# A change to a kernel

A Trainium2 kernel in raw Bass. Each change is traced through the code before it is run; then its result is given, and at the end why.

## The inputs

The reference program's inputs, by name, type and shape:

~~~text
L0_attn_hidden_states: float32 [16, 512, 128]
L0_attn_Wq: float32 [128, 128]
L0_attn_bq: float32 [128]
L0_attn_Wk: float32 [128, 128]
L0_attn_bk: float32 [128]
L0_attn_Wv: float32 [128, 128]
L0_attn_bv: float32 [128]
L0_attn_Wo: float32 [128, 128]
L0_attn_bo: float32 [128]
L0_attn_rel_emb: float32 [257, 8]
L0_attn_M: float32 [16, 8, 8]
L0_attn_z: float32 [16, 8]
L0_attn_gate_alpha: float32 []
L0_ffn_router_DE: float32 [128, 8]
L0_ffn_w_in_shared_FD: float32 [256, 128]
L0_ffn_w_out_shared_DF: float32 [128, 256]
L0_ffn_w_swiglu_FD: float32 [256, 128]
L0_ffn_w_in_eDF: float32 [8, 128, 256]
L0_ffn_w_swiglu_eDF: float32 [8, 128, 256]
L0_ffn_w_out_eFD: float32 [8, 256, 128]
~~~

## The kernel

This version passes the check below. Parts that the changes do not touch are left out, as marked.

~~~python
from contextlib import ExitStack
import concourse.bass as bass
from concourse import mybir
P = 128
F32, F32R, BF16, U32, I32 = mybir.dt.float32, mybir.dt.float32r, mybir.dt.bfloat16, mybir.dt.uint32, mybir.dt.int32
ALU, ACT, AX = mybir.AluOpType, mybir.ActivationFunctionType, mybir.AxisListType
EPS = 1e-5
ROWS_AT_ONCE = 512
GROUP_TILES = (10, 6)
EARLY_TILES = 6
class Ring:
    def __init__(self, sem, per):
        self.sem, self.per = sem, per
# ... lines 14 to 29 left out
def mean_and_variance(dve, STATS, work, done):
    D = P
    dve.tensor_tensor(work[0], STATS[:, :, 1:2], STATS[:, :, 4:5], ALU.add).then_inc(done.sem, 1)
    dve.tensor_tensor(work[1], STATS[:, :, 1:2], STATS[:, :, 4:5], ALU.subtract).then_inc(done.sem, 1)
    dve.tensor_tensor(work[5], STATS[:, :, 2:3], STATS[:, :, 5:6], ALU.add).then_inc(done.sem, 1)
    dve.wait_ge(done.sem, 1)
    dve.tensor_scalar(work[2], work[0], 0.5, None, ALU.mult).then_inc(done.sem, 1)
    dve.wait_ge(done.sem, 2)
    dve.tensor_scalar(work[3], work[1], 0.5, None, ALU.mult).then_inc(done.sem, 1)
    dve.wait_ge(done.sem, 5)
    dve.tensor_tensor(work[4], work[3], work[3], ALU.mult).then_inc(done.sem, 1)
    dve.wait_ge(done.sem, 6)
    dve.scalar_tensor_tensor(out=work[6], in0=work[5], scalar=1.0 / D, in1=work[4], op0=ALU.mult, op1=ALU.add).then_inc(done.sem, 1)
    dve.wait_ge(done.sem, 7)
def ffn_phase(nc, io, X, STATS, tag, store, rows, first, meanwhile=None):
    D, E, F = P, io["router"].shape[1], io["w_in"].shape[2]
    C = F // P
    T = 4
    W = ROWS_AT_ONCE
    NA = X.shape[1] // T
    PAIR = 2
    CUT = GROUP_TILES[0]
    GROUPS = ((0, CUT), (CUT, NA))
    TILES = tuple(2 * (hi - lo) + E - 1 for lo, hi in GROUPS)
    JOBS = NA + sum(TILES)
    CAPS = tuple((hi - lo) * W + W for lo, hi in GROUPS)
# ... lines 56 to 62 stand in the diff
    ALL = PAIR * T
    KMAX = max(hi - lo for lo, hi in GROUPS)
    def is_a(n):
        return n < NA
    def group_of(n):
        return 0 if n < FIRST_B[1] else 1
    def b_of(n):
        return n - NA
    with ExitStack() as ctx, ExitStack() as phase:
        def sb(name, shape, dt=F32):
            return ctx.enter_context(nc.sbuf_tensor(f"{tag}_{name}", shape, dt))
        def ps(name, shape, dt=F32):
            return ctx.enter_context(nc.psum_tensor(f"{tag}_{name}", shape, dt))
        signals = []
        def signal(name):
            signals.append(ctx.enter_context(nc.semaphore(f"{tag}_{name}")))
            return signals[-1]
        raw = sb("raw", [P, RAW, F])
        w_shared = sb("w_shared", [P, 6, F], F32R)
        w_expert = sb("w_expert", [P, RW, 6, F], F32R)
        router32, router = sb("router32", [P, E]), sb("router", [P, 2, E], F32R)
        ident = rows.ident
        ranks = sb("ranks", [P, PAIR * T, E])
        order32, order = sb("order32", [P, 2, P]), sb("order", [P, 2, P], BF16)
        bases = sb("bases", [P, 2, E])
        steps = sb("steps", [P, E, KMAX])
        upto = sb("upto", [P, E, E])
        places = sb("places", [P, max(TILES)])
        starts = sb("starts", [P, max(TILES)])
        rstd, std = sb("rstd", [P, NA * T, 1]), sb("std", [P, NA * T, 1])
# ... lines 93 to 102 stand in the diff
        oT, y = sb("oT", [P, W]), sb("y", [P, 2, T, D])
        zg = sb("zg", [P, RZ, 2, T, D])
        scores, rest = sb("scores", [P, PAIR * T, E]), sb("rest", [P, PAIR * T, E])
        tied, lead = sb("tied", [P, PAIR * T, E]), sb("lead", [P, PAIR * T, 1])
        top = sb("top", [P, 2, 2, PAIR * T, 1])
# ... lines 108 to 112 left out
        row32 = sb("row32", [P, NA // PAIR, 2 * PAIR * T, 1])
# ... lines 114 to 117 left out
        over = sb("over", [P, E, KMAX])
        chunks, ends = sb("chunks", [P, E, 1]), sb("ends", [P, E, 1])
        summed = sb("summed", [P, E, E])
        passed = sb("passed", [P, max(TILES), E])
        skip = sb("skip", [P, E])
        jumped = sb("jumped", [P, max(TILES), E])
        which, where = sb("which", [P, max(TILES), 1]), sb("where", [P, max(TILES), 1])
        which_i, where_i = sb("which_i", [P, 2, max(TILES)], I32), sb("where_i", [P, 2, max(TILES)], I32)
        filled_i = sb("filled_i", [P, 2, E], I32)
        ps_x, ps_mid, ps_gate = ps("ps_x", [P, W]), ps("ps_mid", [P, 2, W]), ps("ps_gate", [P, 2, W])
        ps_out, ps_back, ps_route = ps("ps_out", [P, W]), ps("ps_back", [P, W]), ps("ps_route", [P, W])
        router_in, const_in, shared_in = signal("router_in"), signal("const_in"), signal("shared_in")
        raw_in = [signal(f"raw_in{k}") for k in range(RAW)]
        raw_hi, raw_lo = signal("raw_hi"), signal("raw_lo")
        kept = signal("kept")
        consts, stats_done, sqrt_done, rstd_done = (signal(x) for x in ("consts", "stats_done", "sqrt_done", "rstd_done"))
        xn_done, turned, xhi_done, xlo_done = (signal(x) for x in ("xn_done", "turned", "xhi_done", "xlo_done"))
        score_done, part_taken, scored, chain, tanh_done, gate_done = (
            signal(x) for x in ("score_done", "part_taken", "scored", "chain", "tanh_done", "gate_done"))
        rank_done, ranked, row_step, index_done = (signal(x) for x in ("rank_done", "ranked", "row_step", "index_done"))
        map_step, map_done, home_done, cleared = (signal(x) for x in ("map_step", "map_done", "home_done", "cleared"))
        scaled = signal("scaled")
        sent = rows.sent
        weights_in = [signal(f"weights_in{k}") for k in range(RW)]
        rows_in = [signal(f"rows_in{k}") for k in range(RG)]
        mid_done, silu_done, h_done, hhi_done, hlo_done, out_done = (
# ... lines 144 to 150 stand in the diff
            piece = (lambda x: w_shared[:, x, :]) if is_a(n) else (lambda x: w_expert[:, n % RW, x, :])
            return lambda a: piece(2 * part + a)[:, c * P:(c + 1) * P]
# ... lines 153 to 158 stand in the diff
        LATE = [t for t in range(HERE) if t not in [gathered_at(n) for n in range(JOBS)]]
        def sent_by(t):
# ... lines 161 to 179 stand in the diff
                            sp.dma_start(rows.x[g][at:at + W].rearrange("(p c) d -> p c d", p=P), zero[:]).then_inc(cleared, 16)
            def clear_after(g, e):
                at = sp.value_load(filled_i[0:1, g, e:e + 1], min_val=0, max_val=(E - 1) * CAPS[g] + CAPS[g] - W)
                sp.dma_start(rows.x[g][bass.ds(at, W)].rearrange("(p c) d -> p c d", p=P), zero[:]).then_inc(cleared, 16)
            def load_expert(n):
                g, m = group_of(n), n - FIRST_B[group_of(n)]
                if m == 0:
                    sp.wait_ge(cleared, 16 * (E * (g + 1) + 2 * (E - 1) * first))
                    last = GROUPS[g][1] - 1
                    for t in (last - 1, last):
                        sp.wait_ge(sent[t % RX], sent_by(t))
                at = sp.value_load(where_i[0:1, g, m:m + 1], min_val=0, max_val=E * CAPS[g] + (E - 2) * W)
# ... lines 192 to 197 stand in the diff
                elif first:
                    sp.wait_ge(kept, 16 * E)
                sp.dma_start(w_expert[:, n % RW].bitcast(F32),
                             rows.w[bass.ds(which_e, 1)].rearrange("a p x f -> p (a x) f")).then_inc(weights_in[n % RW], 16)
            def store_rows(n):
# ... lines 203 to 208 stand in the diff
            sp.dma_start(router32[:], io["router"]).then_inc(router_in, 16)
            if not first:
                sp.dma_start(w_shared[:].bitcast(F32), rows.w[E]).then_inc(shared_in, 16)
                constants_in()
            if first:
                shared = (io["w_in_s"], io["w_gate_s"], io["w_out_s"].rearrange("(c p) d -> p c d", p=P))
                for i, src in enumerate(shared):
                    to = raw[:, i, :].rearrange("p (c d) -> p c d", c=C) if i == 2 else raw[:, i, :]
                    sp.dma_start(to, src).then_inc(raw_in[i], 16)
                for i in range(PIECES):
# ... lines 219 to 224 left out
                    src = (io["w_in"][e], io["w_gate"][e], io["w_out"][e].rearrange("(c p) d -> p c d", p=P))[part]
                    to = raw[:, k, :].rearrange("p (c d) -> p c d", c=C) if part == 2 else raw[:, k, :]
                    sp.dma_start(to, src).then_inc(raw_in[k], 16)
                    if part == 2 and e > 1:
                        keep = e - 2
                        sp.wait_ge(raw_lo, 3 + 3 * keep + 3)
                        sp.dma_start(rows.w[keep], w_expert[:, keep % RW].bitcast(F32)).then_inc(kept, 16)
                for keep in (E - 2, E - 1):
                    sp.wait_ge(raw_lo, 3 + 3 * keep + 3)
                    sp.dma_start(rows.w[keep], w_expert[:, keep % RW].bitcast(F32)).then_inc(kept, 16)
# ... lines 235 to 238 left out
                clear_after(0, e)
            for n in range(NA - 2, JOBS + 4):
                if NA + 5 <= n < NA + 5 + E:
                    if n == NA + 5:
                        sp.wait_ge(map_done, 4)
# ... lines 244 to 256 stand in the diff
        @block.tensor
        def _(pe):
            def product(out, lhs, rhs, start, stop):
                for i, (a, b) in enumerate(((0, 0), (0, 1), (1, 0))):
                    ins = pe.matmul(out, lhs(a), rhs(b), start=start and i == 0, stop=stop and i == 2)
                return ins
            def turn_in(n):
                if is_a(n):
                    pe.wait_ge(xn_done, n + 1)
                    src = xn[:, n % RN]
                else:
                    pe.wait_ge(rows_in[n % RG], 16 * rows_loads(n))
                    src = xg[:, n % RG]
# ... lines 270 to 276 stand in the diff
                if n > 0:
                    pe.wait_ge(scored, n)
                if n % 2 == 1 and n >= 3:
                    pe.wait_ge(ranked, (n - 1) // 2)
                parts = router[:].rearrange("p a e -> p (a e)")
                for t in range(T):
                    for i, x in enumerate((xT_hi, xT_lo)):
                        ins = pe.matmul(ps_route[:, t * 2 * E:(t + 1) * 2 * E], x[:, n % 2, t * P:(t + 1) * P], parts,
                                        start=(t == 0 and i == 0), stop=(t == T - 1 and i == 1), skip_group_check=True)
                ins.then_inc(score_done, 1)
# ... lines 287 to 293 stand in the diff
                          skip_group_check=True)
                for t in range(ALL):
                    later = ALL - t
                    ins = pe.matmul(ps_route[:, (t + 1) * E:(ALL + 1) * E].rearrange("p (s e) -> p s e", s=later), order[:, 1, :],
                                    sel[:, t:t + 1, :].broadcast_to([P, later, E]), start=False, stop=(t == ALL - 1),
                                    skip_group_check=True)
                ins.then_inc(rank_done, 1)
            def unit(n, c):
                u = 2 * n + c
                if c == 0:
                    pe.wait_ge(xlo_done, n + 1)
                    if n == 0:
                        if first:
# ... lines 307 to 309 left out
                    elif not is_a(n):
                        pe.wait_ge(weights_in[n % RW], 16 * (b_of(n) // RW + 1))
                if u >= 2:
                    pe.wait_ge(h_done, u - 1)
                for part, dst in ((0, ps_mid), (1, ps_gate)):
                    ins = product(dst[:, u % 2, :], weight_of(n, part, c), lambda b: (xT_hi, xT_lo)[b][:, n % 2, :], True, True)
                ins.then_inc(mid_done, 1)
# ... lines 317 to 324 left out
            def turn_out(m):
# ... lines 326 to 328 left out
                elif m > 0:
                    pe.wait_ge(y_done, b_of(m - 1) + 1)
                for t in range(T):
                    ins = pe.transpose(ps_back[:, t * P:(t + 1) * P], oT[:, t * P:(t + 1) * P], ident[:])
                ins.then_inc(out_turned, 1)
            turn_in(0)
            pe.wait_ge(consts, 3)
# ... lines 336 to 351 left out
        def _(act):
            def x_high(n):
# ... lines 354 to 356 left out
                act.copy(xT_hi[:, n % 2, :], ps_x[:]).then_inc(xhi_done, 1)
            def h_high(u):
# ... lines 359 to 361 left out
                act.copy(h_hi[:, u % RH, :], h[:, u % RH, :]).then_inc(hhi_done, 1)
            def leave(m):
# ... lines 364 to 366 left out
                act.copy(oT[:], ps_out[:]).then_inc(oT_done, 1)
            def weight_high(i):
                k = i % RAW
                part = i % 3
                to = w_shared[:, 2 * part, :] if i < 3 else w_expert[:, (i // 3 - 1) % RW, 2 * part, :]
                act.wait_ge(raw_in[k], 16 * (i // RAW + 1))
                if i >= 3 and i // 3 - 1 >= RW:
                    act.wait_ge(kept, 16 * (i // 3 - 1 - RW + 1))
                act.activation(to, raw[:, k, :], ACT.Copy, scale=0.5 if part == 2 else 1.0).then_inc(raw_hi, 1)
# ... lines 376 to 382 stand in the diff
                if k == 0:
# ... lines 384 to 391 stand in the diff
            act.activation(warm[:], eps[:], ACT.Sqrt)
            act.wait_ge(stats_done, 7)
            act.activation(std[:], var, ACT.Sqrt, bias=eps[:, 0:1]).then_inc(sqrt_done, 1)
            if first:
                for i in range(3):
                    weight_high(i)
            x_high(0)
            for n in range(JOBS + 4):
                for c in range(C):
                    u = 2 * n + c
                    if c == 1 and 0 <= n - 2 < JOBS:
                        leave(n - 2)
                    if n < JOBS:
# ... lines 405 to 408 left out
                    if 0 <= u - 1 < C * JOBS:
                        h_high(u - 1)
                    if c == 0 and n + 1 < JOBS:
# ... lines 412 to 420 left out
                    if 0 <= n - 3 < NA:
# ... lines 422 to 426 left out
        def _(pool):
            def scatter(t):
                q, g = t // PAIR, 0 if t < CUT else 1
                pool.wait_ge(index_done, q + 1)
                for k in range(2):
                    pool.wait_ge(scaled, 2 * t + k + 1)
                    for s in range(T):
                        pool.indirect_dma_start(rows.x[g], bass.IndirectOffsetOnAxis(index[:, q, k, t % PAIR * T + s, :], 0),
                                                xe[:, t % RX, k, s, :], None).then_inc(sent[t % RX], 16)
            def gather(t):
                q, g = t // PAIR, 0 if t < CUT else 1
                pool.wait_ge(home_done, g + 1)
                if t >= RZ:
                    pool.wait_ge(z_added, t - RZ + 1)
                for k in range(2):
# ... lines 442 to 455 stand in the diff
                if n >= RN:
                    dve.wait_ge(turned, n - RN + 1)
                    dve.wait_ge(scaled, 2 * (n - RN) + 2)
                for t in range(T):
                    r = n * T + t
                    ins = dve.tensor_scalar(xn[:, n % RN, t, :], X[:, r, :], mean[:, r, :], rstd[:, r, :],
                                            ALU.subtract, ALU.mult)
                ins.then_inc(xn_done, 1)
            def x_low(n):
# ... lines 465 to 470 stand in the diff
                if half == 0 and q > 0:
                    dve.wait_ge(chain, 12 * (q - 1) + 6)
                part = ps_route[:, 0:MIXED].rearrange("p (t a e) -> p t a e", t=T, a=2)
                to = scores[:, half * T:(half + 1) * T, :]
                dve.tensor_copy(to, part[:, :, 0, :]).then_inc(part_taken, 1)
                dve.wait_ge(part_taken, n + 1)
                dve.tensor_tensor(to, to, part[:, :, 1, :], ALU.add).then_inc(scored, 1)
            def choose(q, k):
                left = (scores, rest)[k]
                wide = [P, PAIR * T, E]
                done = 12 * q + 6 * k
# ... lines 482 to 487 left out
                dve.wait_ge(chain, done + 1)
                dve.tensor_tensor(pick[:, q % 2, k], left[:], top[:, q % 2, k].broadcast_to(wide), ALU.is_equal).then_inc(chain, 1)
                dve.wait_ge(chain, done + 2)
                dve.tensor_tensor(tied[:], pick[:, q % 2, k], ranks[:], ALU.mult).then_inc(chain, 1)
                dve.wait_ge(chain, done + 3)
                dve.tensor_reduce(lead[:], tied[:], AX.X, ALU.max).then_inc(chain, 1)
                dve.wait_ge(chain, done + 4)
                dve.tensor_tensor(pick[:, q % 2, k], ranks[:], lead[:].broadcast_to(wide), ALU.is_equal).then_inc(chain, 1)
                dve.wait_ge(chain, done + 5)
                if k == 0:
                    dve.scalar_tensor_tensor(out=rest[:], in0=pick[:, q % 2, 0], scalar=-3e38, in1=scores[:],
                                             op0=ALU.mult, op1=ALU.add).then_inc(chain, 1)
                    dve.wait_ge(chain, done + 6)
                else:
                    if q >= 2:
                        dve.wait_ge(rank_done, q - 1)
                    dve.tensor_tensor(chosen[:, q % 2], pick[:, q % 2, 0], pick[:, q % 2, 1], ALU.add).then_inc(chain, 1)
            def gates(q):
# ... lines 506 to 508 left out
                dve.tensor_scalar(gate[:, q % 2], tanh[:], 0.5, 0.5, ALU.mult, ALU.add).then_inc(gate_done, 1)
            def number(q):
                g = 0 if 2 * q < CUT else 1
                head = 2 * q in (0, CUT)
# ... lines 513 to 516 left out
                dve.tensor_tensor(row[:], ps_route[:, 0:ALL * E].rearrange("p (t e) -> p t e", t=ALL),
                                  before.rearrange("p (t e) -> p t e", t=1).broadcast_to([P, ALL, E]), ALU.add).then_inc(row_step, 1)
                dve.tensor_tensor(count[:, (q + 1) % 2, :], ps_route[:, ALL * E:(ALL + 1) * E], before, ALU.add).then_inc(ranked, 1)
                dve.wait_ge(row_step, 3 * q + 1)
                dve.tensor_tensor(rowed[:], pick[:, q % 2], row[:].rearrange("p (k t) e -> p k t e", k=1).broadcast_to([P, 2, ALL, E]),
                                  ALU.mult).then_inc(row_step, 1)
                dve.wait_ge(row_step, 3 * q + 2)
                dve.tensor_reduce(row32[:, q], rowed[:].rearrange("p k t e -> p (k t) e"), AX.X, ALU.add).then_inc(row_step, 1)
                dve.wait_ge(row_step, 3 * q + 3)
                dve.tensor_copy(index[:, q].rearrange("p k t a -> p (k t) a"), row32[:, q]).then_inc(index_done, 1)
                dve.wait_ge(index_done, q + 1)
            def make_map(g):
# ... lines 529 to 535 stand in the diff
                dve.tensor_copy(filled_i[:, g, :], total).then_inc(map_step, 1)
                dve.wait_ge(map_step, done + 2)
                dve.tensor_tensor(over[:, :, 0:K], filled[:].broadcast_to([P, E, K]), steps_g, ALU.is_gt).then_inc(map_step, 1)
                dve.wait_ge(map_step, done + 3)
                dve.tensor_reduce(chunks[:], over[:, :, 0:K], AX.X, ALU.add).then_inc(map_step, 1)
                dve.wait_ge(map_step, done + 4)
                dve.tensor_tensor(summed[:], upto[:], chunks[:].rearrange("p e a -> p a e").broadcast_to([P, E, E]), ALU.mult).then_inc(map_step, 1)
                dve.tensor_scalar(skip[:], chunks[:].rearrange("p e a -> p (e a)"), -float(W), float(CAPS[g]), ALU.mult, ALU.add).then_inc(map_step, 1)
                dve.wait_ge(map_step, done + 6)
                dve.tensor_reduce(ends[:], summed[:], AX.X, ALU.add).then_inc(map_step, 1)
                dve.wait_ge(map_step, done + 7)
                wide = [P, M, E]
                dve.tensor_tensor(passed[:, 0:M, :], ends[:].rearrange("p e a -> p a e").broadcast_to(wide),
                                  places[:, 0:M].rearrange("p (m a) -> p m a", a=1).broadcast_to(wide), ALU.is_le).then_inc(map_step, 1)
                dve.wait_ge(map_step, done + 8)
                dve.tensor_reduce(which[:, 0:M, :], passed[:, 0:M, :], AX.X, ALU.add).then_inc(map_step, 1)
                dve.tensor_tensor(jumped[:, 0:M, :], passed[:, 0:M, :],
                                  skip[:].rearrange("p (a e) -> p a e", a=1).broadcast_to(wide), ALU.mult).then_inc(map_step, 1)
                dve.wait_ge(map_step, done + 10)
                dve.tensor_copy(which_i[:, g, 0:M], which[:, 0:M, :].rearrange("p m a -> p (m a)")).then_inc(map_done, 1)
# ... lines 556 to 561 stand in the diff
                wide = [P, L, E - 1]
                dve.tensor_tensor(past[:, 0:L, :], drawn.broadcast_to(wide),
                                  bases[:, g, 1:E].rearrange("p (a e) -> p a e", a=1).broadcast_to(wide), ALU.is_ge).then_inc(map_step, 1)
                dve.wait_ge(map_step, done + 12)
                dve.tensor_tensor(past[:, 0:L, :], past[:, 0:L, :],
                                  skip[:, 0:E - 1].rearrange("p (a e) -> p a e", a=1).broadcast_to(wide), ALU.mult).then_inc(map_step, 1)
                dve.wait_ge(map_step, done + 13)
                dve.tensor_reduce(moved[:, 0:L, :], past[:, 0:L, :], AX.X, ALU.add).then_inc(map_step, 1)
                dve.wait_ge(map_step, done + 14)
                dve.tensor_tensor(home[:, pairs].rearrange("p q k t a -> p (q k t) a"), drawn, moved[:, 0:L, :],
# ... lines 572 to 579 left out
            def add_shared(m):
                dve.wait_ge(out_turned, m + 1)
                tile = X[:, m * T:(m + 1) * T, :].rearrange("p t d -> p (t d)")
                dve.tensor_tensor(tile, ps_back[:], tile, ALU.add).then_inc(added, 1)
            def add_routed(t):
                tile = X[:, t * T:(t + 1) * T, :]
                dve.wait_ge(z_in[t % RZ], got_by(t))
                dve.wait_ge(added, t + 1)
                dve.tensor_tensor(tile, tile, zg[:, t % RZ, 0], ALU.add).then_inc(z_step, 1)
                dve.wait_ge(z_step, t + 1)
                dve.tensor_tensor(tile, tile, zg[:, t % RZ, 1], ALU.add).then_inc(z_added, 1)
                if store is None:
                    dve.wait_ge(z_added, t + 1)
                    for s in range(T):
                        dve.bn_stats(STATS[:, t * T + s, :], X[:, t * T + s, :])
            def weight_low(i):
# ... lines 596 to 599 left out
                dve.scalar_tensor_tensor(out=to[:, 2 * part + 1, :], in0=raw[:, k, :], scalar=0.5 if part == 2 else 1.0,
                                         in1=to[:, 2 * part, :].bitcast(F32), op0=ALU.mult, op1=ALU.subtract).then_inc(raw_lo, 1)
            dve.memset(eps[:], EPS)
            dve.memset(zero[:], 0.0).then_inc(consts, 1)
# ... lines 604 to 609 left out
            dve.tensor_copy(router[:, 0, :], router32[:]).then_inc(consts, 1)
            dve.wait_ge(consts, 2)
            dve.tensor_tensor(router[:, 1, :], router32[:], router[:, 0, :].bitcast(F32), ALU.subtract).then_inc(consts, 1)
            if first:
# ... lines 614 to 617 left out
            for n in range(JOBS + 4):
                for c in range(C):
                    u = 2 * n + c
                    if c == 0 and n % 2 == 1 and 3 <= n <= NA + 1:
                        number((n - 3) // 2)
                    if n < JOBS:
# ... lines 624 to 626 left out
                            dve.wait_ge(hlo_done, u - RH + 1)
                        dve.tensor_tensor(h[:, u % RH, :], silu[:, u % RH, :], ps_gate[:, u % 2, :], ALU.mult).then_inc(h_done, 1)
                    if c == 1 and is_a(n + 2):
                        normalise(n + 2)
                    if c == 0 and n % 2 == 1 and 3 <= n <= NA + 1:
# ... lines 632 to 643 stand in the diff
                    if c == 1 and is_a(n) and n % 2 == 1:
                        choose(n // 2, 0)
                    if c == 0 and n % 2 == 0 and 2 <= n <= NA:
                        choose((n - 2) // 2, 1)
                    if c == 1:
                        for i in pieces_at(n):
                            weight_low(i + 3)
                        for g in range(2):
                            if n == GROUPS[g][1] + 2:
                                make_map(g)
                        if meanwhile is not None and n >= NA + 4:
                            meanwhile(dve, n - NA - 4)
                        if gathered_at(n) is not None:
                            add_routed(gathered_at(n))
            for t in LATE:
                add_routed(t)
        phase.close()
        if first:
            clear(nc, signals)
def attention_phase(nc, io, X, STATS, tables, rows):
    D = X.shape[2]
    H, HD = io["head_of"].shape[1], io["M"].shape[1]
    Q = X.shape[1]
    QPB = 4
    S = QPB * P
    B = Q // QPB
    HG = 4
# ... lines 671 to 674 left out
    HALF = 2 * P
    PER = 2 * SETS
    ITEMS = B * PER
    BAND = 2 * P
    PAD = 31
    WIDE = BAND + PAD
# ... lines 681 to 703 left out
    with ExitStack() as ctx:
        def sb(name, shape, dt=F32):
            return ctx.enter_context(nc.sbuf_tensor(f"at_{name}", shape, dt))
        def ps(name, shape, dt=F32):
            return ctx.enter_context(nc.psum_tensor(f"at_{name}", shape, dt))
        def ring(name, per):
            return Ring(ctx.enter_context(nc.semaphore(f"at_{name}")), per)
        ident, wq, wk, wv, wo, bq, bk, bv, bo, rs, mz, gate = (
# ... lines 712 to 718 left out
        xn, xT = sb("xn", [P, QPB, D]), sb("xT", [P, S])
# ... lines 720 to 725 left out
        src = sb("src", [P, 2, HG, WIDE])
# ... lines 727 to 767 left out
        y_prod, y_done = ring("y_prod", 1), ring("y_done", 1)
# ... lines 769 to 805 left out
        def _(pe):
# ... lines 807 to 820 left out
            def add_turned(c, k):
                kp, hp = k // 2, k % 2
                for i in range(2):
                    for n in range(2):
                        kb = 2 * kp + n
                        for l in range(2):
# ... lines 827 to 829 left out
                            ins = pe.matmul(ps_t[:, i, HALF * n + P * l:HALF * n + P * (l + 1)],
# ... lines 831 to 844 left out
            def band_product(c, k):
# ... lines 846 to 852 left out
                for i in range(2):
                    rows = slice(32 * (2 * hp + i), 32 * (2 * hp + i) + ROW)
                    ins = pe.matmul(ps_r[:, i, 0:BAND], qs[rows, r, s, rows_of(c, l)], rs[rows, :], start=True, stop=True)
                ins.then_inc(qr_done.sem, 1)
            def values(c, kb):
# ... lines 858 to 864 left out
                for g in range(HG):
                    at = (HG * s + g) * (HD + 1)
                    ins = pe.matmul(ps_v[32 * g:32 * g + 32, 0:HALF], v[:, r, kb, at:at + 32],
# ... lines 868 to 897 left out
            def turn_x(c):
# ... lines 899 to 901 left out
                for t in range(QPB):
                    ins = pe.transpose(misc[:, t * P:(t + 1) * P], xn[:, t, :], ident[:])
                ins.then_inc(xT_turned.sem, 1)
            def project(c, k):
# ... lines 906 to 918 left out
                elif place == PROJECT_V:
# ... lines 920 to 923 left out
                    for t in range(QPB):
                        ins = pe.matmul(misc[:, t * P:(t + 1) * P], xT[:, t * P:(t + 1) * P], wv[:], start=True, stop=True)
                    ins.then_inc(v_proj.sem, 1)
            def leave(c, k):
                b, r, place = leaving(c), 1 - par_of(c), (c % PER, k)
                if place in TURN_OUT:
# ... lines 930 to 938 left out
                    for s in range(SETS):
                        ins = pe.transpose(misc[:, s * P:(s + 1) * P], oc[:, p, s, :], ident[:])
                    ins.then_inc(o_turned.sem, 1)
                elif place in GLOBAL:
# ... lines 943 to 951 left out
                    for t in range(2):
                        i0 = (2 * n + t) * P
                        ins = pe.matmul(misc[:, t * (D + H):(t + 1) * (D + H)], sigma[:, r, i0:i0 + P], mz[:],
                                        start=True, stop=True)
                    ins.then_inc(g_prod.sem, 1)
                elif place == TURN_MIXED:
                    pe.wait_ge(mixed_done.sem, mixed_done.at(b, 1))
                    maximum_left(c)
                    for t in range(QPB):
                        ins = pe.transpose(misc[:, t * P:(t + 1) * P], glob[:, t, :], ident[:])
                    ins.then_inc(mixed_turned.sem, 1)
                elif place == PROJECT_OUT:
                    pe.wait_ge(mixedT_done.sem, mixedT_done.at(b, 1))
                    for t in range(QPB):
                        ins = pe.matmul(misc[:, t * P:(t + 1) * P], mixedT[:, t * P:(t + 1) * P], wo[:], start=True, stop=True)
# ... lines 967 to 1063 left out
        def _(pool):
# ... lines 1065 to 1113 left out
            def gather(p):
                t, s, k = EARLY_TILES + p // (2 * QPB), p % (2 * QPB) // 2, p % 2
                z = rows.z[0 if t < GROUP_TILES[0] else 1]
                late_added.wait(pool, p - RL, 1)
                pool.indirect_dma_start(late[:, p % RL, :], None, z,
                                        bass.IndirectOffsetOnAxis(rows.home[:, t // 2, k, t % 2 * QPB + s, :], 0)).then_inc(rows.late[p % RL], 16)
            def normalise(b):
# ... lines 1121 to 1127 left out
                for t in range(QPB):
                    row = b * QPB + t
                    ins = pool.tensor_scalar(xn[:, t, :], X[:, row, :], mean[:, row, :], rstd[:, row, :],
# ... lines 1131 to 1158 left out
        def _(sp):
            def fetch_rel(c, l):
# ... lines 1161 to 1169 left out
                for g in range(4):
                    first = P - 1 - 32 * g if qb == 0 else 0
                    last = BAND - 1 - 32 * g if qb == QPB - 1 else WIDE
# ... lines 1173 to 1227 left out
        def _(dve):
# ... lines 1229 to 1258 left out
            def normalise_first():
                for t in range(QPB):
                    ins = dve.tensor_scalar(xn[:, t, :], X[:, t, :], mean[:, t, :], rstd[:, t, :], ALU.subtract, ALU.mult)
# ... lines 1262 to 1289 left out
            def leave(c, k):
# ... lines 1291 to 1325 left out
                elif place in STATS_OUT:
                    if place == STATS_OUT[0]:
                        dve.wait_ge(y_done.sem, y_done.at(b, 1))
# ... lines 1329 to 1332 left out
            def add_late(p):
# ... lines 1334 to 1337 left out
                dve.tensor_tensor(X[:, row, :], X[:, row, :], late[:, p % RL, :], ALU.add).then_inc(late_added.sem, 1)
# ... lines 1339 to 1373 left out
def attention_tables(nc, ctx, io):
    D, H = io["x"].shape[2], io["head_of"].shape[1]
    def sb(name, shape, dt=F32):
        return ctx.enter_context(nc.sbuf_tensor(f"tab_{name}", shape, dt))
    tables = Buffers()
    tables.ident = sb("ident", [P, P])
# ... lines 1380 to 1386 left out
def table_scratch(nc, ctx, io):
    NREL = io["rel"].shape[1]
    def sb(name, shape, dt=F32):
        return ctx.enter_context(nc.sbuf_tensor(f"scr_{name}", shape, dt))
    def signal(name):
        return ctx.enter_context(nc.semaphore(f"scr_{name}"))
# ... lines 1393 to 1404 left out
        signal(x) for x in ("scaled", "split_rel", "picked", "gated"))
    return scratch
def table_steps(dve, io, tables, scratch, u):
    mz, bk, wk, gate, rs = tables.mz, tables.bk, tables.wk, tables.gate, tables.rs
    H, HD = io["head_of"].shape[1], io["M"].shape[1]
    D, SCALE = io["x"].shape[2], float(HD) ** -0.5
    NREL = io["rel"].shape[1]
    if u == 0:
        dve.tensor_scalar(wk[:], wk[:], SCALE, None, ALU.mult)
        dve.tensor_tensor(bk[:], bk[:], scratch.rel_left[:], ALU.add).then_inc(scratch.scaled, 1)
        dve.tensor_scalar(scratch.near[:], scratch.rel[:, 1:NREL], scratch.rel[:, 0:1], SCALE, ALU.subtract,
                          ALU.mult).then_inc(scratch.split_rel, 1)
# ... lines 1417 to 1425 left out
    elif u == 3:
        dve.wait_ge(scratch.split_rel, 3)
        dve.tensor_scalar(scratch.chosen[:], scratch.near_lo[:].bitcast(F32), scratch.part_of[:, 1:2], None,
                          ALU.mult).then_inc(scratch.picked, 1)
# ... lines 1430 to 1433 left out
    elif u == 5:
        dve.tensor_scalar(scratch.gate1[:], gate[:, 1:2], 1.0, None, ALU.add).then_inc(scratch.gated, 1)
# ... lines 1436 to 1438 left out
        dve.tensor_scalar(gate[:, 3:4], gate[:, 2:3], -1.0, 1.0, ALU.mult, ALU.add).then_inc(scratch.gated, 1)
    elif u == 6:
# ... lines 1441 to 1443 left out
        dve.tensor_scalar(scratch.m_gated[:], scratch.m_sb[:], gate[:, 3:4], None, ALU.mult).then_inc(scratch.gated, 1)
# ... lines 1445 to 1450 left out
def load_phase(nc, io, X, STATS, tables, scratch):
# ... lines 1452 to 1454 left out
    with ExitStack() as ctx, ExitStack() as phase:
        signals = []
        def signal(name):
            signals.append(ctx.enter_context(nc.semaphore(f"load_{name}")))
            return signals[-1]
        x_in = [signal(f"x_in{k}") for k in range(PIECES)]
        const_in = signal("const_in")
# ... lines 1462 to 1473 left out
        def _(act):
            for to, src in loads:
                act.dma_start(to, src).then_inc(const_in, 16)
            act.wait_ge(const_in, 16 * len(loads))
# ... lines 1478 to 1486 left out
def row_buffers(nc, ctx, io, ident):
    E, F, D = io["router"].shape[1], io["w_in"].shape[2], P
    def dram(name, shape):
        return nc.dram_tensor(name, shape, F32, kind="Internal").ap()
    rows = Buffers()
    rows.ident = ident
    rows.w = dram("rows_w", [E + 1, P, 6, F])
# ... lines 1494 to 1501 stand in the diff
    rows.z_in = [ctx.enter_context(nc.semaphore(f"z_in{k}")) for k in range(3)]
    rows.late = [ctx.enter_context(nc.semaphore(f"late{k}")) for k in range(4)]
    rows.stored = ctx.enter_context(nc.semaphore("stored"))
    return rows
def macaron_layer(nc, io, out):
    D = io["x"].shape[2]
    ROWS = io["x"].shape[1]
    with ExitStack() as ctx:
        X = ctx.enter_context(nc.sbuf_tensor("X", [P, ROWS, D], F32))
        STATS = ctx.enter_context(nc.sbuf_tensor("STATS", [P, ROWS, 6], F32))
        tables = attention_tables(nc, ctx, io)
        rows = row_buffers(nc, ctx, io, tables.ident)
# ... lines 1514 to 1519 left out
def _shape_constants(rows):
    import numpy as _np
    head_of = _np.kron(_np.eye(16), _np.ones((8, 1))).astype(_np.float32)[rows]
    part_of = _np.zeros((32, 4, 2), _np.float32)
    part_of[:, 0, 0] = part_of[:, 2, 0] = part_of[:, 1, 1] = 1.0
    part_of = part_of.reshape(128, 2)
    return {"head_of": head_of, "part_of": part_of}
def _row_constants():
    import numpy as _np
# ... lines 1529 to 1539 stand in the diff
    import numpy as _np
    import concourse.bacc as _bacc
    from concourse import mybir as _mybir
    from concourse.bass_utils import run_bass_kernel_spmd as _run
    nc = _bacc.Bacc("TRN2", target_bir_lowering=False, num_devices=1)
    x = _np.asarray(inputs["L0_attn_hidden_states"])
    f, a = "L0_ffn_", "L0_attn_"
    p = _np.arange(128)
    rows = (4 * (p % 4) + p // 32) * 8 + p % 32 // 4
    rel = _np.asarray(inputs[a + "rel_emb"])
    host = {
        "x": x.reshape(-1, 128, x.shape[-1]),
# ... lines 1552 to 1555 left out
        "w_in_s": _np.asarray(inputs[f + "w_in_shared_FD"]).T,
        "w_gate_s": _np.asarray(inputs[f + "w_swiglu_FD"]).T,
        "w_out_s": _np.asarray(inputs[f + "w_out_shared_DF"]).T,
        "ident": _np.eye(128, dtype=_np.float32),
        "wq": _np.asarray(inputs[a + "Wq"]).T[:, rows],
# ... lines 1561 to 1574 left out
        "ranks": _np.tile(_np.arange(8, 0, -1, dtype=_np.float32), (128, 8, 1)),
    }
    arrays, io = {}, {}
    for name, a in host.items():
        a = _np.ascontiguousarray(a)
        arrays["in_" + name] = a
        io[name] = nc.dram_tensor("in_" + name, a.shape, _mybir.dt.from_np(a.dtype), kind="ExternalInput").ap()
# ... lines 1582 to 1588 left out
~~~

## The check

Each version is built for the chip and then run in the instruction-level simulator with its race detector on. The run must end, and the outputs must be finite and agree with the reference within bounds. A version can fail by a data race, a semaphore race, a deadlock, NaN or inf, wrong values, a read of memory that it has not written, or a refusal by the build. The simulator fills memory that was never written with NaN and refuses most reads of bytes that still belong to an earlier tile.

## Change 1, to the kernel above

~~~diff
--- before.py
+++ after.py
@@ -56,7 +56,9 @@
     FIRST_B = (NA, NA + TILES[0])
     LAG = 3
     RH = 6
-    RN, RG, RW, RX, RZ = 6, 3, 4, len(rows.sent), len(rows.z_in)
+    RN, RG, RW, RX, RZ, RI = 6, 3, 4, len(rows.sent), len(rows.z_in), 8
+    TOKENS = NA * W
+    MAP_STEPS = 14 if first else 11
     RAW = 8
     PIECES = 3 * E
     MIXED = T * (2 * E)
@@ -93,10 +95,12 @@
         eps, warm = sb("eps", [P, 1]), sb("warm", [P, 1])
         moments = sb("moments", [P, 7, NA * T, 1])
         mean, var = moments[:, 2], moments[:, 6]
-        zero = sb("zero", [P, T, D])
+        zero = sb("zero", [P, T, D + 1])
+        ids = sb("ids", [P, NA + 1, 2, T])
         xn = sb("xn", [P, RN, T, D])
-        xe = sb("xe", [P, RX, 2, T, D])
-        xg = sb("xg", [P, RG, T, D])
+        xe = sb("xe", [P, RX, 2, T, D + 1])
+        xg = sb("xg", [P, RG, T, D + 1])
+        row_ids = sb("row_ids", [P, RI, T, 1], U32)
         xT_hi, xT_lo = sb("xT_hi", [P, 2, W], F32R), sb("xT_lo", [P, 2, W], F32R)
         silu, h = sb("silu", [P, RH, W]), sb("h", [P, RH, W])
         h_hi, h_lo = sb("h_hi", [P, RH, W], F32R), sb("h_lo", [P, RH, W], F32R)
@@ -144,7 +148,8 @@
             signal(x) for x in ("mid_done", "silu_done", "h_done", "hhi_done", "hlo_done", "out_done"))
         oT_done, out_turned, added, y_done = (signal(x) for x in ("oT_done", "out_turned", "added", "y_done"))
         z_out = [signal(f"z_out{k}") for k in range(2)]
-        z_in = rows.z_in
+        z_in = rows.z_in if first else [signal(f"z_back{k}") for k in range(RZ)]
+        ids_done = signal("ids_done")
         z_step, z_added, stored = signal("z_step"), signal("z_added"), rows.stored
         block = phase.enter_context(nc.Block())
         def weight_of(n, part, c):
@@ -153,6 +158,9 @@
         def pieces_at(n):
             return [i for i in (2 * n - 2, 2 * n - 1) if first and 0 <= i < PIECES]
         def gathered_at(n):
+            if not first:
+                t = n - FIRST_B[1] - 7
+                return t if n < JOBS and GROUPS[0][0] <= t < GROUPS[0][1] else None
             t = (n - FIRST_B[1] - 7) // 2
             return t if n < JOBS and (n - FIRST_B[1] - 7) % 2 == 0 and GROUPS[0][0] <= t < GROUPS[0][1] else None
         HERE = EARLY_TILES if first else NA
@@ -161,19 +169,20 @@
             earlier = 0 if first else len(range(t % RX, NA, RX))
             return 16 * 2 * T * (earlier + t // RX + 1)
         def got_by(t):
-            earlier = 0 if first else len(range(t % RZ, EARLY_TILES, RZ))
-            return 16 * 2 * T * (earlier + t // RZ + 1)
+            return 16 * 2 * (T if first else 1) * (t // RZ + 1)
+        def z_written(n):
+            return 16 * (1 if first else T) * (b_of(n) // 2 + 1)
         def rows_loads(n):
             return len([k for k in range(NA, n + 1) if k % RG == n % RG])
         @block.sync
         def _(sp):
             def constants_in():
                 for to, name in ((ranks, "ranks"), (order32, "order"), (bases, "bases"), (steps, "steps"), (upto, "upto"),
-                                 (places, "places"), (starts, "starts")):
+                                 (places, "places"), (starts, "starts"), (ids, "ids")):
                     sp.dma_start(to[:], io[name]).then_inc(const_in, 16)
             def clear_spare():
                 if first:
-                    sp.wait_ge(consts, 1)
+                    sp.wait_ge(consts, 4)
                     for g in range(2):
                         for s in range(E - 1):
                             at = E * CAPS[g] + s * W
@@ -192,6 +201,8 @@
                 which_e = sp.value_load(which_i[0:1, g, m:m + 1], min_val=0, max_val=E)
                 if b_of(n) >= RG:
                     sp.wait_ge(turned, n - RG + 1)
+                    if not first:
+                        sp.wait_ge(ids_done, b_of(n - RG) + 1)
                 sp.dma_start(xg[:, n % RG], rows.x[g][bass.ds(at, W)].rearrange("(p c) d -> p c d", p=P)).then_inc(rows_in[n % RG], 16)
                 if b_of(n) >= RW:
                     sp.wait_ge(out_done, 2 * (n - RW) + 2)
@@ -203,6 +214,15 @@
                 g, m = group_of(n), n - FIRST_B[group_of(n)]
                 sp.wait_ge(y_done, b_of(n) + 1)
                 sp.dma_start(rows.z[g][m * W:(m + 1) * W].rearrange("(p c) d -> p c d", p=P), y[:, n % 2]).then_inc(z_out[n % 2], 16)
+            def load_back(t):
+                last = FIRST_B[0 if t < CUT else 1] + TILES[0 if t < CUT else 1] - 1
+                for n in (last - 1, last):
+                    sp.wait_ge(z_out[n % 2], z_written(n))
+                if t >= RZ:
+                    sp.wait_ge(z_added, t - RZ + 1)
+                for k in range(2):
+                    at = k * TOKENS + t * W
+                    sp.dma_start(zg[:, t % RZ, k], rows.t[at:at + W].rearrange("(p c) d -> p c d", p=P)).then_inc(z_in[t % RZ], 16)
             def store_result(t):
                 sp.wait_ge(z_added, t + 1)
                 sp.dma_start(store[:, t * T:(t + 1) * T, :], X[:, t * T:(t + 1) * T, :]).then_inc(stored, 16)
@@ -244,13 +264,19 @@
                     clear_after(1, n - NA - 5)
                 if NA <= n + 2 < JOBS:
                     load_expert(n + 2)
-                if NA <= n - 4 < JOBS:
+                if first and NA <= n - 4 < JOBS:
                     store_rows(n - 4)
+                if not first and gathered_at(n + 1) is not None:
+                    load_back(gathered_at(n + 1))
                 if store is not None and gathered_at(n - 1) is not None:
                     store_result(gathered_at(n - 1))
             if store is not None:
-                for t in LATE:
+                for t in LATE[:RZ]:
+                    load_back(t)
+                for i, t in enumerate(LATE):
                     store_result(t)
+                    if i + RZ < len(LATE):
+                        load_back(LATE[i + RZ])
                 sp.wait_ge(stored, 16 * NA)
             if first:
                 sp.wait_ge(shared_in, 16)
@@ -270,7 +296,7 @@
                 if n >= 1:
                     pe.wait_ge(xlo_done, n)
                 for t in range(T):
-                    ins = pe.transpose(ps_x[:, t * P:(t + 1) * P], src[:, t, :], ident[:])
+                    ins = pe.transpose(ps_x[:, t * P:(t + 1) * P], src[:, t, 0:D], ident[:])
                 ins.then_inc(turned, 1)
             def score(n):
                 pe.wait_ge(xlo_done, n + 1)
@@ -287,7 +313,7 @@
             def rank(q):
                 pe.wait_ge(chain, 12 * q + 12)
                 if q == 0:
-                    pe.wait_ge(consts, 4)
+                    pe.wait_ge(consts, 5)
                 pe.wait_ge(scored, min(2 * q + 3, NA))
                 sel = chosen[:, q % 2]
                 pe.matmul(ps_route[:, 0:ALL * E], order[:, 0, :], sel.rearrange("p t e -> p (t e)"), start=True, stop=False,
@@ -376,7 +402,7 @@
             def rows_out(m):
                 act.wait_ge(out_turned, m + 1)
                 if b_of(m) >= 2:
-                    act.wait_ge(z_out[m % 2], 16 * (b_of(m) // 2))
+                    act.wait_ge(z_out[m % 2], z_written(m - 2))
                 act.copy(y[:, m % 2].rearrange("p t d -> p (t d)"), ps_back[:]).then_inc(y_done, 1)
             def scale(t, k):
                 q = t // PAIR
@@ -384,8 +410,11 @@
                     act.wait_ge(gate_done, q + 1)
                     if t >= RX:
                         act.wait_ge(sent[t % RX], sent_by(t - RX))
+                    if t == 0:
+                        act.wait_ge(const_in, 16 * 8)
+                    act.copy(xe[:, t % RX, :, :, D:D + 1].rearrange("p k s a -> p k (s a)"), ids[:, t])
                 for s in range(T):
-                    ins = act.activation(xe[:, t % RX, k, s, :], xn[:, t % RN, s, :], ACT.Copy,
+                    ins = act.activation(xe[:, t % RX, k, s, 0:D], xn[:, t % RN, s, :], ACT.Copy,
                                          scale=gate[:, q % 2, k, t % PAIR * T + s, :])
                 ins.then_inc(scaled, 1)
             act.wait_ge(consts, 1)
@@ -442,14 +471,24 @@
                     for s in range(T):
                         pool.indirect_dma_start(zg[:, t % RZ, k, s, :], None, rows.z[g],
                                                 bass.IndirectOffsetOnAxis(home[:, q, k, t % PAIR * T + s, :], 0)).then_inc(z_in[t % RZ], 16)
+            def scatter_out(n):
+                pool.wait_ge(y_done, b_of(n) + 1)
+                pool.wait_ge(ids_done, b_of(n) + 1)
+                for c in range(T):
+                    pool.indirect_dma_start(rows.t, bass.IndirectOffsetOnAxis(row_ids[:, n % RI, c, :], 0),
+                                            y[:, n % 2, c, :], None).then_inc(z_out[n % 2], 16)
             for t in range(NA):
                 scatter(t)
-            for g, (lo, hi) in enumerate(GROUPS):
-                last = FIRST_B[g] + TILES[g] - 1
-                for n in (last - 1, last):
-                    pool.wait_ge(z_out[n % 2], 16 * (b_of(n) // 2 + 1))
-                for t in range(lo, min(hi, HERE)):
-                    gather(t)
+            if first:
+                for g, (lo, hi) in enumerate(GROUPS):
+                    last = FIRST_B[g] + TILES[g] - 1
+                    for n in (last - 1, last):
+                        pool.wait_ge(z_out[n % 2], z_written(n))
+                    for t in range(lo, min(hi, HERE)):
+                        gather(t)
+            else:
+                for n in range(NA, JOBS):
+                    scatter_out(n)
         @block.vector
         def _(dve):
             def normalise(n):
@@ -465,6 +504,12 @@
                 dve.wait_ge(xhi_done, n + 1)
                 dve.tensor_tensor(xT_lo[:, n % 2, :], ps_x[:], xT_hi[:, n % 2, :].bitcast(F32),
                                   ALU.subtract).then_inc(xlo_done, 1)
+            def take_ids(n):
+                dve.wait_ge(rows_in[n % RG], 16 * rows_loads(n))
+                if b_of(n) >= RI:
+                    dve.wait_ge(z_out[n % 2], z_written(n - RI))
+                dve.tensor_copy(row_ids[:, n % RI].rearrange("p c a -> p (c a)"),
+                                xg[:, n % RG, :, D:D + 1].rearrange("p c a -> p (c a)")).then_inc(ids_done, 1)
             def take_scores(n):
                 q, half = divmod(n, PAIR)
                 dve.wait_ge(score_done, n + 1)
@@ -529,7 +574,7 @@
                 q = GROUPS[g][1] // PAIR
                 M, K = TILES[g], GROUPS[g][1] - GROUPS[g][0]
                 total = count[:, q % 2, :]
-                done = 14 * g
+                done = MAP_STEPS * g
                 steps_g = steps[:, :, 0:K]
                 dve.wait_ge(ranked, q)
                 dve.tensor_tensor(filled[:].rearrange("p e a -> p (e a)"), total, bases[:, g, :], ALU.subtract).then_inc(map_step, 1)
@@ -556,6 +601,8 @@
                 dve.tensor_reduce(where[:, 0:M, :], jumped[:, 0:M, :], AX.X, ALU.add).then_inc(map_step, 1)
                 dve.wait_ge(map_step, done + 11)
                 dve.tensor_tensor(where_i[:, g, 0:M], where[:, 0:M, :].rearrange("p m a -> p (m a)"), starts[:, 0:M], ALU.add).then_inc(map_done, 1)
+                if not first:
+                    return
                 pairs = slice(GROUPS[g][0] // PAIR, q)
                 L = K // PAIR * 2 * ALL
                 drawn = row32[:, pairs].rearrange("p q r a -> p (q r) a")
@@ -632,12 +679,15 @@
                         gates((n - 3) // 2)
                     if c == 0 and n + 1 < JOBS:
                         x_low(n + 1)
+                        if not first and not is_a(n + 1):
+                            take_ids(n + 1)
                     if 0 <= u - 1 < C * JOBS:
                         h_low(u - 1)
                     if c == 0 and 0 <= n - 3 < NA:
                         add_shared(n - 3)
                     if c == 0 and n == 0:
-                        dve.wait_ge(const_in, 16 * 7)
+                        dve.wait_ge(const_in, 16 * 8)
+                        dve.tensor_copy(zero[:, :, D:D + 1].rearrange("p c a -> p (c a)"), ids[:, NA, 0]).then_inc(consts, 1)
                         dve.tensor_copy(order[:], order32[:]).then_inc(consts, 1)
                     if c == 0 and is_a(n):
                         take_scores(n)
@@ -1494,8 +1544,9 @@
     rows.x, rows.z = [], []
     for g, tiles in enumerate(GROUP_TILES):
         tall = E * (tiles + 1) * ROWS_AT_ONCE + (E - 1) * ROWS_AT_ONCE
-        rows.x.append(dram(f"rows_x{g}", [tall, D]))
+        rows.x.append(dram(f"rows_x{g}", [tall, D + 1]))
         rows.z.append(dram(f"rows_z{g}", [(2 * tiles + E - 1) * ROWS_AT_ONCE, D]))
+    rows.t = dram("rows_t", [(2 * sum(GROUP_TILES) + 1) * ROWS_AT_ONCE, D])
     rows.index, rows.home = (ctx.enter_context(nc.sbuf_tensor(x, [P, sum(GROUP_TILES) // 2, 2, 8, 1], U32))
                              for x in ("rows_index", "rows_home"))
     rows.sent = [ctx.enter_context(nc.semaphore(f"sent{k}")) for k in range(2)]
@@ -1529,11 +1580,16 @@
     f = _np.float32
     tall = _np.array([(tiles + 1) * ROWS_AT_ONCE for tiles in GROUP_TILES], f)
     most = 2 * max(GROUP_TILES) + 7
+    tiles = sum(GROUP_TILES)
+    ids = _np.arange(2 * tiles * ROWS_AT_ONCE, dtype=f).reshape(2, tiles, 128, 4)
+    spare = 2 * tiles * ROWS_AT_ONCE + _np.arange(ROWS_AT_ONCE, dtype=f).reshape(1, 1, 128, 4)
+    ids = _np.concatenate([ids, _np.broadcast_to(spare, (2, 1, 128, 4))], 1).transpose(0, 2, 1, 3)
     every = lambda a: _np.broadcast_to(_np.asarray(a, f), (128,) + _np.shape(a))
     return {"order": _np.stack([_np.triu(_np.ones((128, 128), f), 1), _np.ones((128, 128), f)], 1),
             "bases": every(tall[:, None] * _np.arange(8)),
             "steps": every(_np.tile(ROWS_AT_ONCE * _np.arange(max(GROUP_TILES)), (8, 1))),
             "upto": every(_np.tril(_np.ones((8, 8), f))),
+            "ids": ids.transpose(1, 2, 0, 3),
             "places": every(_np.arange(most)),
             "starts": every(ROWS_AT_ONCE * _np.arange(most))}
 def kernel(**inputs):
~~~

### Trace

1. Hunks in order.
 - Constants: RI=8, TOKENS=8192, MAP_STEPS 14 or 11.
 - SBUF: `zero`, `xe`, `xg` widen to D+1; new `ids`, `row_ids`.
 - Semaphores: `z_in` becomes private in the second phase; `ids_done` is new.
 - Schedule helpers: `gathered_at`, `got_by`, `z_written`.
 - SP: eighth constant, `clear_spare` waits for 4, `ids_done` wait, `load_back`, tail order.
 - PE: `0:D` slice, consts 5.
 - ACT: `z_written`, id copy in `scale`.
 - Pool: `scatter_out` replaces gathers in the second phase.
 - DVE: `take_ids`, early return of `make_map`, const_in 128, copy into `zero`.
 - DRAM and host: `rows.x` D+1, `rows.t`, `ids`.

2. Sizes. NA=16, CUT=10, E=8, so TILES=(27,19), FIRST_B=(16,43), JOBS=62. RX=2, RZ=3.

3. Host ids. (2,16,128,4) joined with a spare (2,1,128,4) gives (2,17,128,4). After `transpose(0,2,1,3)` it is (2,128,17,4), and after `transpose(1,2,0,3)` it is (128,17,2,4), which matches `[P, NA + 1, 2, T]`. The value at (p,t,k,s) is k·8192+512t+4p+s. `load_back` reads `k * TOKENS + t * W` as "(p c) d", the same formula. The greatest id is 16895 and `rows.t` has 33·512=16896 rows. These integers are exact in fp32.

4. Do operands match? `xe[..., D:D+1]` as "p k (s a)" is [P,2,4], as is `ids[:, t]`. `zero` as "p (c a)" is [P,4], as is `ids[:, NA, 0]`. `take_ids` is [P,4] to [P,4]. All are fp32 or U32 in SBUF, on ACT or DVE. The indirect source is [P,D] against D-wide `rows.t`, and `xe` is D+1 against `rows.x`.

5. consts. Memset of `zero` gives 1, router copies give 2 and 3, the zero column 4, order 5. SP waits for 4 and PE's `rank` for 5. The column copy follows the memset over the same bytes; between them `dve.wait_ge(consts, 2)` stands, which includes the memset. `const_in` receives 8·16=128 and both waiters ask for 128. Closed.

6. Can `clear_spare` at 4 deadlock in the first phase? DVE reaches the copy at n=0 once the eight constants and the shared weights are in. The call sites of `clear_spare` and of the first-phase `constants_in` are left out. The shared raw loads are printed before the piece loop, and the printed lines show no cycle.

7. `scale`. At k==0 ACT waits for gate, `sent`, and at t=0 const_in, then copies the id columns of both k. The copy has no increment; the activation behind it on ACT raises `scaled`, and the Trainium skill's PSUM page calls the ScalarE queue strict FIFO. The scatter waits for `scaled` 2t+k+1. Slot reuse waits `sent_by(t - RX)` before the copy.

8. `take_ids`. At DVE n=15 it takes job 16, with the rows_in wait. At b=8 (n=24) it waits `z_out[0]` ≥ z_written(16)=64, the four DMAs that read slot 0. Last: b=45, waiting for job 53. Job 24 is taken in loop 23, while y of job 16 leaves near loop 19, so the wait does not circle. `load_expert(19)` waits turned 17 and ids_done 1, so xg slot 1 is not overwritten before both readers finish.

9. `scatter_out`. It follows 16 scatters; the last needs index_done 8 (DVE n=17) and scaled 32 (about ACT n=18). `rows_out(18)` needs z_out[0] ≥ 64 later than that, so ACT does not block its own supplier. y slot n%2 is reused only after z_written(n-2). For b=2 that is 64. In the first phase the formula gives 16, the old value.

10. Which rows carry no token? `clear_after` writes 512 rows from the fill point, covering the partial chunk, with spare ids 16384 upward. Spare tiles of `rows.x` hold the same from the first phase's `clear_spare`. Total chunks are at least 20, so at most 7 spare tiles of group 0 are used, as cleared. No garbage id arises. Within one tile the spare ids are distinct, so no single DMA repeats a destination row.

11. Do two tiles write the same spare row unordered? Tiles n and n-2 are ordered through y and z_out. Tiles n and n-1 can both be in flight, and both may name row 16384. The Trainium skill's DMA page says that DMAs through one queue are not ordered. The overlap is real, though confined to rows that `load_back` never reads. A detector that follows index values and does not order one queue could report it. This stays open as a risk.

12. `load_back(t)`, t<10: issued at SP n=49+t, waiting z_out for jobs 41 and 42: z_written(42)=64·14=896, z_written(41)=832. Can later increments meet these early? Job 43's DMAs need y_done, which needs job 41's full count, so no. Group 1 scatters meanwhile write ids of t≥10, disjoint rows. Every id below 16384 of the group is written before being read.

13. z slots. t=3 waits z_added 1 before overwriting slot 0; got_by(3)=32·2=64, two DMAs per turn, and the previous turn was consumed. SP at n=52 waits for DVE's add at n=50, whose rows are already loaded. Tail: 10, 11, 12 load; store 10, load 13 (waits z_added 11, met); store 11, load 14; store 12, load 15. DVE's LATE loop takes 10 to 15 in the same order. `store_result` at n=51 waits z_added 1. No cycle.

14. `make_map`. Second phase steps: filled, filled_i, over, chunks, summed, skip, ends, passed, which, jumped, where = 11, so `done=11*g` fits. map_done remains 2 per group. `home_done` has no printed waiter in the second phase once `gather` is not called.

15. Space grows by 16+544+64+48+128=800 bytes per partition, plus four semaphores. The total cannot be formed from the printed lines.

16. Forecast: the counts, slots and shapes close. The riskiest new access is the adjacent tiles' overlapping scatter into spare rows of `rows.t`; no line orders it, but nothing reads those rows. For the rows actually read, the waits `z_out[n % 2], z_written(n)` in `load_back` close the access. A pass is more likely, with a data race as the main alternative.

Verdict before the run: it passes the check (chance of passing: 68 in 100).

### Result

The version failed with a data race.

~~~text
RaceCondition: Single-core race (core 0)
WRITE(rows_t) without proper synchronization with prior op WRITE(rows_t) that updates ffn2_z_out1 to 752, but this WRITE only waited on ffn2_z_out1 >= 704 since its last clear or decrement (16 increments before that are not counted). Both are SDMA packets (numbered per (queue, engine) ring, over the whole run, in the order their producers registered them): prior is packet #734 on SWDGE queue 0 (qPoolDynamic) engine 5; current is packet #736 on SWDGE queue 0 (qPoolDynamic) engine 0: different SDMA engines of one queue, and nothing but a waited semaphore orders packets across engines. Remedy: wa [cut]
Prior Instruction I-43207 :  PL DMACopy out=[dt.float32@rows_t_set:[[128, 16896], [1, 128]]] in=[dt.float32@ffn2_y_set+768:[[1024, 128], [1, 128]], dt.uint32@ffn2_row_ids_set+30:[[32, 128], [1, 1]], R[Pool_last_index_43205]] queue=qPoolDynamic mode=Copy oob_is_err=True cce_op=AluOpType.bypass single_packet=False ant_dge_precooked=False  update:S[ffn2_z_out1]+=16
Current Instruction I-43215 :  PL DMACopy out=[dt.float32@rows_t_set:[[128, 16896], [1, 128]]] in=[dt.float32@ffn2_y_set:[[1024, 128], [1, 128]], dt.uint32@ffn2_row_ids_set:[[32, 128], [1, 1]], R[Pool_last_index_43213]] queue=qPoolDynamic mode=Copy oob_is_err=True cce_op=AluOpType.bypass single_packet=False ant_dge_precooked=False  update:S[ffn2_z_out0]+=16
~~~

## Trying a fix

Step 11: jobs 39 (`ffn2_row_ids` +30, `ffn2_y` +768: piece 2) and 40 (piece 0) share spare rows. Pool's inherited wait, 704, ends at job 37; job 39's piece raises `ffn2_z_out1` to 752. Job 40 needs `z_written(39)`, 768. The remedy text is cut.

~~~diff
--- before.py
+++ after.py
@@ -475,4 +475,6 @@
                 pool.wait_ge(y_done, b_of(n) + 1)
                 pool.wait_ge(ids_done, b_of(n) + 1)
+                if n > NA:
+                    pool.wait_ge(z_out[(n - 1) % 2], z_written(n - 1))
                 for c in range(T):
                     pool.indirect_dma_start(rows.t, bass.IndirectOffsetOnAxis(row_ids[:, n % RI, c, :], 0),
~~~

Each job's scatters now follow the full count of the job before, so any two tiles are ordered; the four scatters of one tile name distinct rows. The count closes: job 39 ends at 768, and job 41 raises that semaphore only after this wait. Pool waits only on DMAs already issued, so no cycle arises. No space or semaphore is added. The remaining risk is a later fault in `load_back` or the tail, where the printed counts close. Chance of passing: 86 in 100.

The patched version passed the check.

The run confirms that the added wait closes the reported race and that no other fault follows in this check; the patched version was not run on a chip. The patch cures the fault, but gives up the overlap of neighbouring tiles' scatters, even where both hold tokens only. "Pool waits only on DMAs already issued" fits the added line alone: `y_done` and `ids_done` come from ACT and DVE.

## Why change 1 failed

The deciding rule is in the message and the Trainium skill's DMA page alike: only a waited semaphore orders writes on different engines. Before the change none was needed: `store_rows` gave each tile its own rows, `m * W:(m + 1) * W`, of `rows.z`.

On a chip the plain writes collide only in rows from 16384 up, while `load_back` reads below 16384, so by the code results are unharmed; not run.

The trace in hindsight. Step 11 reached the cause, noted that a detector following index values could report it, then left it "open as a risk". Step 16 named it the riskiest new access and a data race the main alternative, yet forecast a pass with "nothing reads those rows". That gave weight to a point which does not bear on a write-write overlap. The stated check fails on a data race, and two unordered writes to the same memory are one, whether or not anything reads it.

The printed code settled the overlap. `ids[:, NA, 0]` fills every padding row from the same 512 ids. `rows_out` waits only for tile m-2, and `scatter_out` in the failing version waits for no `z_out` at all. With 10240 routed rows in group 0, at least 20 and at most 27 chunks are used, so spare tiles or partly filled chunks must occur among the 27 tiles, and neighbours of that kind were to be expected. The step should have been ranked as the likely first failure. The slot and wait counts in steps 8, 12 and 13 recount correctly, and the patched version passed with them unchanged.

To carry over. When a change may send rows of several DMAs to the same destination rows, as it does here with padding rows and shared dummy rows, check that every two DMAs that may be in flight together write disjoint rows or have a semaphore wait between them. That nobody reads the dummy rows protects the result but not the race check.
